# A change to a kernel

A Trainium2 kernel in raw Bass. Each change is traced through the code before it is run; then its result is given, and at the end why.

## The inputs

From the reference program:

~~~python
kernel_name = 'mk_decoder_postln_d1_seqx_r2_1c31dc'
~~~

The reference program's inputs, by name, type and shape:

~~~text
x: float32 [8, 512, 512]
ctx_1024: float32 [8, 512, 512]
L0_attn_qn_w: float32 [512]
L0_attn_qn_b: float32 [512]
L0_attn_q_w: float32 [512, 512]
L0_attn_q_b: float32 [512]
L0_attn_kvn_w: float32 [512]
L0_attn_kvn_b: float32 [512]
L0_attn_kv_w: float32 [512, 1024]
L0_attn_kv_b: float32 [1024]
L0_attn_out_w: float32 [512, 512]
L0_attn_out_b: float32 [512]
L0_attn_ln_w: float32 [32]
L0_attn_ln_b: float32 [32]
L0_attn_rh_w: float32 [512, 1]
L0_attn_rh_b: float32 [1]
L0_xattn_Wq: float32 [512, 512]
L0_xattn_Wk: float32 [512, 512]
L0_xattn_Wv: float32 [512, 512]
L0_ffn_cn_w1: float32 [512, 512]
L0_ffn_cn_b1: float32 [512]
L0_ffn_cn_w2: float32 [512, 256]
L0_ffn_cn_b2: float32 [256]
L0_ffn_cn_w3: float32 [256, 128]
L0_ffn_cn_b3: float32 [128]
L0_ffn_cn_w4: float32 [128, 1]
L0_ffn_cn_b4: float32 [1]
L0_ffn_gc_w1: float32 [512, 256]
L0_ffn_gc_b1: float32 [256]
L0_ffn_gc_w2: float32 [256, 128]
L0_ffn_gc_b2: float32 [128]
L0_ffn_gc_w3: float32 [128, 1]
L0_ffn_gc_b3: float32 [1]
L0_ffn_adaptive_range: float32 [1]
~~~

## The kernel

This version passes the check below. Parts that the changes do not touch are left out, as marked.

~~~python
from contextlib import ExitStack
import numpy as np
import concourse.bass as bass
from concourse import mybir
F32 = mybir.dt.float32
F32R = mybir.dt.float32r
ACT = mybir.ActivationFunctionType
ALU = mybir.AluOpType
AX_X = mybir.AxisListType.X
P = 128
B, S, D = 8, 512, 512
T = S // P
K = D // P
H, HD = 16, 32
G = 4
HG = H // G
GQ = HG * HD
EPS = 1e-5
DVE_STEPS, POOL_STEPS = 55, 40
QS_DONE = tuple(T * HG * min(i + 1, 14) // 14 for i in range(16))
KS_DONE = tuple(T * HG * min(i, 12) // 12 for i in range(16))
PROJECT_DONE = (3, 5, 6, 8, 10, 11, 13, 15, 16, 16, 16, 16, 16, 16, 16, 16)
WEIGH_AT = (5, 8, 11, 14)
TURN_AT, SAVE_AFTER = (9, 11), (2, 4, 7, 9)
OUT_AT, ADD_AFTER, OUT_BANK = (10, 12, 15, 15), (11, 13, 15, 15), (1, 1, 0, 1)
Z_AT, Z_HIGH_AT, Z_LOW_AFTER = (13, 13, 14, 14), (13, 13, 15, 15), (13, 14, 15, 15)
MAX_AT, SAVE_MAX_AT = 14, 14
X_NORM_AT, STATS_AFTER, FINAL_AFTER, SHIFT_AFTER = (5, 6, 7, 8), (6, 8, 10, 12), 6, 12
MEAN_AFTER, VAR_AFTER, SQUARE_AT = (0, 1), (3, 4), (1, 2)
TURN_HIGH_AT, TURN_LOW_AFTER = (10, 12), (11, 13)
NORM_AFTER, ATTN_HIGH_AT, ATTN_LOW_AFTER = (15, 15, 0, 1), 2, 3
SIDES = (1, 0)
ROW = 3 * HD
def counts(value):
    return not isinstance(value, int) or value > 0
def in_registers(eng, *values):
    for value in values:
        if not isinstance(value, int):
            eng.compute_val(value)
def rows(dram, b):
    return dram[bass.ds(b, 1)].rearrange("o (t p) d -> p (o t) d", p=P)
class Steps:
    def __init__(self):
        self.base, self.n = 0, 0
    def next(self):
        self.n += 1
        return self.base + self.n
    def loop(self, i, per):
        self.start, self.per = self.base + self.n, per
        self.base, self.n = self.start + i * per, 0
    def end(self, passes):
        assert self.n == self.per, (self.n, self.per)
        self.base, self.n = self.start + passes * self.per, 0
def within(done, i):
    return range(done[i - 1] if i else 0, done[i])
def attention_phase(nc, x, x1, w):
    ctx = ExitStack()
    with ctx:
        def sb(name, shape, dt=F32):
            return ctx.enter_context(nc.sbuf_tensor("a_" + name, shape, dt))
        def sem(name):
            return ctx.enter_context(nc.semaphore("a_" + name))
        w_hi = sb("w_hi", [P, K, G, 3 * GQ], F32R)
        w_lo = sb("w_lo", [P, K, G, 3 * GQ], F32R)
        wo_hi = sb("wo_hi", [P, K, D], F32R)
        wo_lo = sb("wo_lo", [P, K, D], F32R)
        qkv_bias = sb("qkv_bias", [P, G, 3 * GQ])
        out_bias = sb("out_bias", [P, D])
        rh_w = sb("rh_w", [P, D])
        rh_b = sb("rh_b", [P, 1])
        head_w = sb("head_w", [P, HD])
        head_b = sb("head_b", [P, HD])
        norm_wb = sb("norm_wb", [P, 4, K])
        cos = sb("cos", [P, T, HD // 2])
        sin = sb("sin", [P, T, HD // 2])
        ident = sb("ident", [P, P])
        ones = sb("ones", [P, HD])
        minus_half = sb("minus_half", [P, T * HG])
        z = sb("z", [P, T, D])
        stats = sb("stats", [P, T, 6])
        moments = sb("moments", [P, T, 2])
        rstd_x = sb("rstd_x", [P, T])
        shift_x = sb("shift_x", [P, T])
        per_step = sb("per_step", [P, T])
        eps_next = sb("eps_next", [P, T])
        eps_now = sb("eps_now", [P, T])
        zT_hi = sb("zT_hi", [P, K, S], F32R)
        zT_lo = sb("zT_lo", [P, K, S], F32R)
        qk = sb("qk", [P, T, 2 * HG, HD])
        v = sb("v", [P, G, T, GQ])
        turn = sb("turn", [P, 2, T * HG * HD])
        n = sb("n", [P, 2, T * HG, HD])
        mean = sb("mean", [P, 2, T * HG])
        rstd = sb("rstd", [P, 2, T * HG])
        nT_hi = sb("nT_hi", [P, 2, S], F32R)
        nT_lo = sb("nT_lo", [P, 2, S], F32R)
        stack = sb("stack", [P, 2, 2 * HG, S], F32R)
        neg_max = sb("neg_max", [P, T, ROW + HG])
        probs = sb("probs", [P, 2, HG, S])
        inverse = sb("inverse", [P, S])
        attnT_hi = sb("attnT_hi", [P, G, S], F32R)
        attnT_lo = sb("attnT_lo", [P, G, S], F32R)
        y = sb("y", [P, T, D])
        raw_kv = probs[:, :, :, :].rearrange("p a b c -> p (a b c)").rearrange(
            "p (k c g n) -> p k c g n", k=K, c=2, g=G)
        raw_q = v[:, :, :, :].rearrange("p a b c -> p (a b c)").rearrange("p (k g n) -> p k g n", k=K, g=G)
        raw_out = raw_kv[:, 0:2].rearrange("p k c g n -> p (k c g n)").rearrange("p (k n) -> p k n", k=K)
        def ps(name):
            return ctx.enter_context(nc.psum_tensor("a_" + name, [P, S], F32))
        bank_max = [ps("max0"), ps("max1")]
        bank_exp = [ps("exp0"), ps("exp1")]
        bank_o, bank_sum = ps("o"), ps("sum")
        bank_t = [ps("t0"), ps("t1")]
        load, load_w, load_out = sem("load"), sem("load_w"), sem("load_out")
        const_done, bias_mm, w_high, w_low = sem("const_done"), sem("bias_mm"), sem("w_high"), sem("w_low")
        out_high, split_done = sem("out_high"), sem("split_done")
        x_in, xvar_done, xrstd_done = sem("x_in"), sem("xvar_done"), sem("xrstd_done")
        xshift_done, z_done = sem("xshift_done"), sem("z_done")
        zT_done, zhi_done, zlo_done = sem("zT_done"), sem("zhi_done"), sem("zlo_done")
        qkv_done, qkv_saved = sem("qkv_done"), sem("qkv_saved")
        turned, mean_done, centred, squared = sem("turned"), sem("mean_done"), sem("centred"), sem("squared")
        var_done, n_done = sem("var_done"), sem("n_done")
        nT_done, nThi_done, nTlo_done = sem("nT_done"), sem("nThi_done"), sem("nTlo_done")
        stacked = [sem("stacked%d" % h) for h in range(HG)]
        score_done, max_done = sem("score_done"), sem("max_done")
        maxrow_done, maxrow_saved = sem("maxrow_done"), sem("maxrow_saved")
        keyscore_done, exp_done, pv_done = sem("keyscore_done"), sem("exp_done"), sem("pv_done")
        attn_done, attn_high, attnT_done = sem("attn_done"), sem("attn_high"), sem("attnT_done")
        out_done, y_in, y_biased, y_sum, x1_out = sem("out_done"), sem("y_in"), sem("y_biased"), sem("y_sum"), sem("x1_out")
        dve_step, pool_step = sem("dve_step"), sem("pool_step")
        loads_w = [(raw_q[:, k], w["q_w"].rearrange("(k p) (g n) -> p k g n", p=P, n=GQ)[:, k]) for k in range(K)]
        loads_w += [(raw_kv[:, k, c], w["kv_w"].rearrange("(k p) (c g n) -> p k c g n", p=P, c=2, n=GQ)[:, k, c])
                    for k in range(K) for c in range(2)]
        loads = [(norm_wb[:, :, :], w["norm_wb"])]
        loads += [(qkv_bias[:, :, 0:GQ], w["q_b"].rearrange("(g n) -> g n", g=G).partition_broadcast(P))]
        loads += [(qkv_bias[:, :, (c + 1) * GQ:(c + 2) * GQ],
                   w["kv_b"].rearrange("(c g n) -> c g n", c=2, g=G)[c].partition_broadcast(P)) for c in range(2)]
        loads += [(out_bias[:, :], w["out_b"].partition_broadcast(P)),
                  (rh_w[:, :], w["rh_w"].rearrange("n o -> (n o)").partition_broadcast(P)),
                  (rh_b[:, :], w["rh_b"].partition_broadcast(P))]
        loads += [(head_w[:, :], w["ln_w"].partition_broadcast(P)), (head_b[:, :], w["ln_b"].partition_broadcast(P))]
        loads += [(cos[:, :, :], w["cos"].rearrange("(t p) i -> p t i", p=P)),
                  (sin[:, :, :], w["sin"].rearrange("(t p) i -> p t i", p=P))]
        block = ctx.enter_context(nc.Block())
        def run(eng, unit, steps=None, per=0):
            unit(0, 0, 4, False)
            with eng.Fori(0, B - 2) as b:
                if steps:
                    steps.loop(b, per)
                for g in range(1, G):
                    unit(b, g, 4, True)
                unit(b + 1, 0, 4, True)
            if steps:
                steps.end(B - 2)
            for g in range(1, G):
                unit(B - 2, g, 4, False)
            for g in range(G):
                unit(B - 1, g, G - 1 - g, False)
        @block.sync
        def _(sp):
            def regroup(U, par):
                if counts(U - 1):
                    sp.wait_ge(keyscore_done, T * HG * (U - 1))
                sp.wait_ge(nTlo_done, 2 * U + 2)
                for h in range(HG):
                    src = slice(h * HD, (h + 1) * HD)
                    for j, c, parts in ((h, 0, (nT_hi, nT_lo, nT_hi)), (HG + h, 1, (nT_hi, nT_hi, nT_lo))):
                        for r, part in enumerate(parts):
                            sp.dma_start(stack[r * HD:(r + 1) * HD, par, j, :].bitcast(F32), part[src, c, :].bitcast(F32)).then_inc(stacked[h], 16)
            def unit(b, g, left, more):
                if left >= 2:
                    regroup(G * b + g + 2, g % 2)
                if g == 0 and counts(b):
                    sp.wait_ge(y_sum, T * (b + 1))
                    sp.dma_start(rows(x1, b - 1), y[:, :, :]).then_inc(x1_out, 16)
                if g == 1:
                    if counts(b):
                        sp.wait_ge(x1_out, 16 * b)
                    sp.dma_start(y[:, :, :], rows(x, b)).then_inc(y_in, 16)
                    if more:
                        sp.wait_ge(zT_done, T * (b + 2))
                        sp.dma_start(z[:, :, :], rows(x, b + 2)).then_inc(x_in, 16)
            sp.dma_start(z[:, :, :], rows(x, 0)).then_inc(x_in, 16)
            for dst, src in loads:
                sp.dma_start(dst, src).then_inc(load, 16)
            for dst, src in loads_w:
                sp.dma_start(dst, src).then_inc(load_w, 16)
            sp.wait_ge(zT_done, T)
            sp.dma_start(z[:, :, :], rows(x, 1)).then_inc(x_in, 16)
            sp.wait_ge(w_low, 2 * K)
            sp.wait_ge(bias_mm, 1)
            sp.dma_start(raw_out, w["out_w"].rearrange("(k p) n -> p k n", p=P)).then_inc(load_out, 16)
            regroup(0, 0)
            regroup(1, 1)
            run(sp, unit)
            sp.wait_ge(y_sum, T * (B + 1))
            sp.dma_start(rows(x1, B - 1), y[:, :, :]).then_inc(x1_out, 16)
            sp.wait_ge(x1_out, 16 * B)
        @block.gpsimd
        def _(pool):
            steps = Steps()
            nc.gpsimd.memset(ident[:, :], 0.0).then_inc(pool_step, 1)
            pool.wait_ge(pool_step, steps.next())
            nc.gpsimd.affine_select(out=ident[:, :], in_=ident[:, :], compare_op=ALU.not_equal, fill=1.0,
                                    base=0, pattern=[[-1, P]], channel_multiplier=1).then_inc(const_done, 1)
            nc.gpsimd.memset(ones[:, :], 1.0).then_inc(const_done, 1)
            nc.gpsimd.memset(neg_max[:, :, :], 0.0).then_inc(const_done, 1)
            nc.gpsimd.memset(minus_half[:, :], -0.5).then_inc(pool_step, 1)
            pool.wait_ge(pool_step, steps.next())
            def x_rstd(b):
                pool.wait_ge(xvar_done, b + 1)
                nc.gpsimd.tensor_tensor(rstd_x[:, :], rstd_x[:, :], minus_half[:, 0:T], ALU.pow).then_inc(xrstd_done, 1)
# ... lines 213 to 233 left out
            def wide(a):
                return a.unsqueeze(2).broadcast_to((P, T * HG, HD))
            def centre(U, s):
                c = SIDES[s]
                pool.wait_ge(mean_done, 2 * U + s + 1)
                nc.gpsimd.tensor_tensor(n[:, c], n[:, c], wide(mean[:, c]), ALU.subtract).then_inc(centred, 1)
# ... lines 240 to 253 left out
            def add_bias(b, t):
                pool.wait_ge(y_in, 16 * (b + 1))
                nc.gpsimd.tensor_tensor(y[:, t, :], y[:, t, :], out_bias[:, :], ALU.add).then_inc(y_biased, 1)
            def unit(b, g, left, more):
                U = G * b + g
# ... lines 259 to 290 left out
        def _(dve):
# ... lines 292 to 312 left out
                in_registers(dve, step)
                dve.wait_ge(split_done, 1)
                dve.wait_ge(dve_step, step)
            def x_final(b):
                for t in range(T):
                    last = nc.vector.bn_aggr(moments[:, t, :], stats[:, t, :])
                last.then_inc(dve_step, 1)
                dve.wait_ge(dve_step, steps.next())
                if counts(b):
                    dve.wait_ge(z_done, T * b)
                nc.vector.tensor_scalar(rstd_x[:, :], moments[:, :, 1], 1.0, EPS, ALU.mult, ALU.add).then_inc(xvar_done, 1)
                nc.vector.tensor_scalar(per_step[:, :], per_step[:, :], rh_b[:, 0:1], 0.01, ALU.add, ALU.mult).then_inc(dve_step, 1)
                dve.wait_ge(dve_step, steps.next())
                nc.vector.tensor_scalar(per_step[:, :], per_step[:, :], 0.5, 2.0, ALU.max, ALU.min).then_inc(dve_step, 1)
                dve.wait_ge(dve_step, steps.next())
                nc.vector.tensor_tensor(per_step[:, :], per_step[:, :], per_step[:, :], ALU.mult).then_inc(dve_step, 1)
                dve.wait_ge(dve_step, steps.next())
                nc.vector.reciprocal(per_step[:, :], per_step[:, :]).then_inc(dve_step, 1)
                dve.wait_ge(dve_step, steps.next())
                nc.vector.tensor_scalar(eps_next[:, :], per_step[:, :], EPS, None, ALU.mult).then_inc(dve_step, 1)
                dve.wait_ge(dve_step, steps.next())
            def x_shift(b):
                dve.wait_ge(xrstd_done, b + 1)
                nc.vector.scalar_tensor_tensor(shift_x[:, :], moments[:, :, 0], -1.0, rstd_x[:, :], ALU.mult,
                                               ALU.mult).then_inc(xshift_done, 1)
            def z_low(b, t):
                at = slice(t * P, (t + 1) * P)
                dve.wait_ge(zhi_done, T * b + t + 1)
                nc.vector.tensor_tensor(zT_lo[:, :, at], bank_t[t % 2][:, :].rearrange("p (k n) -> p k n", k=K),
                                        zT_hi[:, :, at].bitcast(F32), ALU.subtract).then_inc(zlo_done, 1)
            def save_qkv(U, g, t):
                dve.wait_ge(qkv_done, T * U + t + 1)
                if t == 0:
                    if counts(U):
                        dve.wait_ge(turned, 2 * U)
                bank = bank_t[t % 2]
                nc.vector.tensor_tensor(qk[:, t].rearrange("p h i -> p (h i)"), bank[:, 0:2 * GQ],
                                        qkv_bias[:, g, 0:2 * GQ], ALU.add)
                nc.vector.tensor_tensor(v[:, g, t, :], bank[:, 2 * GQ:3 * GQ],
                                        qkv_bias[:, g, 2 * GQ:3 * GQ], ALU.add).then_inc(qkv_saved, 1)
            def head_mean(U, s):
                c = SIDES[s]
                dve.wait_ge(turned, 2 * U + s + 1)
                nc.vector.tensor_reduce(mean[:, c], n[:, c], AX_X, ALU.add).then_inc(dve_step, 1)
                dve.wait_ge(dve_step, steps.next())
                nc.vector.tensor_scalar(mean[:, c], mean[:, c], 1.0 / HD, None, ALU.mult).then_inc(mean_done, 1)
            def head_var(U, s, first_of_batch):
                c = SIDES[s]
                if first_of_batch and s == 0:
                    nc.vector.tensor_copy(eps_now[:, :], eps_next[:, :]).then_inc(dve_step, 1)
                    dve.wait_ge(dve_step, steps.next())
                dve.wait_ge(squared, 2 * U + s + 1)
                nc.vector.tensor_reduce(rstd[:, c], turn[:, c, :].rearrange("p (n i) -> p n i", i=HD), AX_X, ALU.add).then_inc(dve_step, 1)
                dve.wait_ge(dve_step, steps.next())
                var = rstd[:, c].rearrange("p (t h) -> p t h", t=T)
                nc.vector.scalar_tensor_tensor(var, var, 1.0 / HD, eps_now[:, :].unsqueeze(2).broadcast_to((P, T, HG)),
                                               ALU.mult, ALU.add).then_inc(var_done, 1)
            def turn_low(U, s, bank):
                c = SIDES[s]
                dve.wait_ge(nThi_done, 2 * U + s + 1)
                nc.vector.tensor_tensor(nT_lo[:, c, :], bank[:, :], nT_hi[:, c, :].bitcast(F32),
                                        ALU.subtract).then_inc(nTlo_done, 1)
            def row_max(U, i):
                h, t = divmod(i, T)
                dve.wait_ge(score_done, T * HG * U + i + 1)
                if i == 0:
                    if counts(U):
                        dve.wait_ge(maxrow_done, U)
                nc.vector.tensor_reduce(neg_max[:, t, ROW + h:ROW + h + 1], bank_max[i % 2][:, :], AX_X, ALU.max,
                                        negate=True).then_inc(max_done, 1)
            def normalise(W, c):
                at = slice(c * P, (c + 1) * P)
                if c == 0:
                    dve.wait_ge(pv_done, T * W + T)
                nc.vector.reciprocal(inverse[:, at], bank_sum[:, at]).then_inc(dve_step, 1)
                dve.wait_ge(dve_step, steps.next())
                last = nc.vector.tensor_tensor(bank_o[:, at], bank_o[:, at], inverse[:, at], ALU.mult)
                if c < T - 1:
                    last.then_inc(dve_step, 1)
                    dve.wait_ge(dve_step, steps.next())
                else:
                    last.then_inc(attn_done, 1)
            def attn_low(W, g):
                dve.wait_ge(attn_high, W + 1)
                nc.vector.tensor_tensor(attnT_lo[:, g, :], bank_o[:, :], attnT_hi[:, g, :].bitcast(F32),
                                        ALU.subtract).then_inc(attnT_done, 1)
            def add_out(b, t):
                dve.wait_ge(y_biased, T * b + t + 1)
                dve.wait_ge(out_done, T * b + t + 1)
                nc.vector.tensor_tensor(y[:, t, :], bank_t[OUT_BANK[t]][:, :], y[:, t, :],
                                        ALU.add).then_inc(y_sum, 1)
            def unit(b, g, left, more):
                U = G * b + g
                for i in range(T * HG):
                    if left >= 1:
                        for m in within(QS_DONE, i):
                            row_max(U + 1, m)
                    for c in range(T):
                        if i == NORM_AFTER[c] and i < 8 and counts(U):
                            normalise(U - 1, c)
                    if i == ATTN_LOW_AFTER and counts(U):
                        attn_low(U - 1, (g - 1) % G)
                    for s in range(2):
                        if left >= 2 and i == MEAN_AFTER[s]:
                            head_mean(U + 2, s)
                        if left >= 2 and i == VAR_AFTER[s]:
                            head_var(U + 2, s, g == 2)
                    if left >= 3 and i in SAVE_AFTER:
                        save_qkv(U + 3, (g + 3) % G, SAVE_AFTER.index(i))
                    for s in range(2):
                        if left >= 2 and i == TURN_LOW_AFTER[s]:
                            turn_low(U + 2, s, bank_t[0 if g == 0 else s])
                    if g == 2 and more and i in STATS_AFTER:
                        x_stats(b + 2, STATS_AFTER.index(i))
                    if g == 3 and more and i == FINAL_AFTER:
                        x_final(b + 2)
                    if g == 3 and more and i == SHIFT_AFTER:
                        x_shift(b + 2)
                    for t in range(2):
                        if g == 0 and counts(b) and i == ADD_AFTER[t]:
                            add_out(b - 1, t)
                    for t in range(T):
                        if g == 0 and left == 4 and i == Z_LOW_AFTER[t]:
                            z_low(b + 1, t)
                    for t in range(2, T):
                        if g == 0 and counts(b) and i == ADD_AFTER[t]:
                            add_out(b - 1, t)
                    for c in range(T):
                        if i == NORM_AFTER[c] and i >= 8:
                            normalise(U, c)
            for t in range(T):
                x_stats(0, t)
            x_final(0)
            x_shift(0)
            for t in range(T):
                z_low(0, t)
            dve.wait_ge(load_w, 16 * len(loads_w))
            for k in range(K):
                dve.wait_ge(w_high, 2 * k + 1)
                nc.vector.scalar_tensor_tensor(w_lo[:, k, :, 0:GQ], raw_q[:, k], norm_wb[:, 0, k:k + 1],
                                               w_hi[:, k, :, 0:GQ].bitcast(F32), ALU.mult, ALU.subtract).then_inc(w_low, 1)
                dve.wait_ge(w_high, 2 * k + 2)
                for c in range(2):
                    at = slice((c + 1) * GQ, (c + 2) * GQ)
                    last = nc.vector.scalar_tensor_tensor(w_lo[:, k, :, at], raw_kv[:, k, c], norm_wb[:, 1, k:k + 1],
                                                          w_hi[:, k, :, at].bitcast(F32), ALU.mult, ALU.subtract)
                last.then_inc(w_low, 1)
            dve.wait_ge(bias_mm, 1)
            for g in range(G):
                bank = (bank_max + [bank_o, bank_sum])[g]
                last = nc.vector.tensor_tensor(qkv_bias[:, g, :], qkv_bias[:, g, :], bank[:, 0:3 * GQ], ALU.add)
            last.then_inc(dve_step, 1)
            dve.wait_ge(dve_step, steps.next())
            for t in range(T):
                save_qkv(0, 0, t)
            for s in range(2):
                head_mean(0, s)
            for t in range(T):
                save_qkv(1, 1, t)
            for s in range(2):
                head_var(0, s, True)
            for t in range(T):
                x_stats(1, t)
            x_final(1)
            for s in range(2):
                turn_low(0, s, bank_t[s])
            for s in range(2):
                head_mean(1, s)
            for t in range(T):
                save_qkv(2, 2, t)
            dve.wait_ge(out_high, 1)
            nc.vector.tensor_tensor(wo_lo[:, :, :], raw_out, wo_hi[:, :, :].bitcast(F32), ALU.subtract).then_inc(w_low, 1)
            x_shift(1)
            for i in range(T * HG):
                row_max(0, i)
                if i in (5, 7):
                    head_var(1, i // 6, False)
            for s in range(2):
                turn_low(1, s, bank_t[s])
            run(dve, unit, steps, DVE_STEPS)
            for c in range(2, T):
                normalise(G * B - 1, c)
            attn_low(G * B - 1, G - 1)
            for t in range(T):
                add_out(B - 1, t)
        @block.scalar
        def _(act):
            def x_norm(b, t):
                act.wait_ge(xshift_done, b + 1)
                nc.scalar.activation(z[:, t, :], z[:, t, :], ACT.Identity, bias=shift_x[:, t:t + 1],
                                     scale=rstd_x[:, t:t + 1]).then_inc(z_done, 1)
            def z_high(b, t):
                at = slice(t * P, (t + 1) * P)
                act.wait_ge(zT_done, T * b + t + 1)
                if counts(G * T * b):
                    act.wait_ge(qkv_done, G * T * b)
                nc.scalar.activation(zT_hi[:, :, at], bank_t[t % 2][:, :].rearrange("p (k n) -> p k n", k=K),
                                     ACT.Copy).then_inc(zhi_done, 1)
            def square(U, s):
                c = SIDES[s]
                act.wait_ge(centred, 2 * U + s + 1)
                nc.scalar.activation(turn[:, c, :], n[:, c].rearrange("p n i -> p (n i)"), ACT.Square).then_inc(squared, 1)
            def turn_high(U, s, bank):
                c = SIDES[s]
                act.wait_ge(nT_done, 2 * U + s + 1)
                if s == 0 and counts(U):
                    for h in range(HG):
                        act.wait_ge(stacked[h], 6 * 16 * U)
                nc.scalar.activation(nT_hi[:, c, :], bank[:, :], ACT.Copy).then_inc(nThi_done, 1)
            def save_max(U, par):
                act.wait_ge(maxrow_done, U + 1)
                nc.scalar.activation(stack[ROW:ROW + HG, par, 0:HG, :],
                                     bank_max[1][ROW:ROW + HG, :].unsqueeze(1).broadcast_to((HG, HG, S)),
                                     ACT.Copy).then_inc(maxrow_saved, 1)
            def exps(U, i):
                kt, h = divmod(i, HG)
                if h == 0 and counts(T * U + kt - 1):
                    act.wait_ge(pv_done, T * U + kt - 1)
                act.wait_ge(keyscore_done, T * HG * U + i + 1)
                nc.scalar.activation(probs[:, kt % 2, h, :], bank_exp[i % 2][:, :], ACT.Exp,
                                     scale=float(1.0 / np.sqrt(np.float32(HD)))).then_inc(exp_done, 1)
            def attn_hi(W, g):
                act.wait_ge(attn_done, W + 1)
                if g == 0 and counts(W):
                    act.wait_ge(out_done, W)
                nc.scalar.activation(attnT_hi[:, g, :], bank_o[:, :], ACT.Copy).then_inc(attn_high, 1)
            def unit(b, g, left, more):
                U = G * b + g
                for i in range(T * HG):
                    for m in within(KS_DONE, i):
                        exps(U, m)
                    if i == ATTN_HIGH_AT and counts(U):
                        attn_hi(U - 1, (g - 1) % G)
                    for s in range(2):
                        if left >= 2 and i == SQUARE_AT[s]:
                            square(U + 2, s)
                        if left >= 2 and i == TURN_HIGH_AT[s]:
                            turn_high(U + 2, s, bank_t[0 if g == 0 else s])
                    for t in range(T):
                        if g == 0 and left == 4 and i == X_NORM_AT[t]:
                            x_norm(b + 1, t)
                        if g == 0 and left == 4 and i == Z_HIGH_AT[t]:
                            z_high(b + 1, t)
                    if i == SAVE_MAX_AT and left >= 1:
                        save_max(U + 1, (g + 1) % 2)
            act.wait_ge(load, 16 * len(loads))
            for t in range(T):
                x_norm(0, t)
            for t in range(T):
                z_high(0, t)
            act.wait_ge(load_w, 16 * len(loads_w))
            for k in range(K):
                nc.scalar.activation(w_hi[:, k, :, 0:GQ], raw_q[:, k], ACT.Copy, scale=norm_wb[:, 0, k:k + 1]).then_inc(w_high, 1)
                for c in range(2):
                    at = slice((c + 1) * GQ, (c + 2) * GQ)
                    last = nc.scalar.activation(w_hi[:, k, :, at], raw_kv[:, k, c], ACT.Copy, scale=norm_wb[:, 1, k:k + 1])
                last.then_inc(w_high, 1)
            for s in range(2):
                square(0, s)
            for s in range(2):
                turn_high(0, s, bank_t[s])
            act.wait_ge(load_out, 16)
            nc.scalar.activation(wo_hi[:, :, :], raw_out, ACT.Copy).then_inc(out_high, 1)
            for s in range(2):
                square(1, s)
            act.wait_ge(split_done, 1)
            save_max(0, 0)
            for s in range(2):
                turn_high(1, s, bank_t[s])
            run(act, unit)
            attn_hi(G * B - 1, G - 1)
        @block.tensor
        def _(pe):
            mm = nc.tensor.matmul
            pe.wait_ge(const_done, 3)
            def transpose_z(b, t):
                pe.wait_ge(z_done, T * b + t + 1)
                for k in range(K):
                    last = nc.tensor.transpose(bank_t[t % 2][:, k * P:(k + 1) * P], z[:, t, k * P:(k + 1) * P], ident[:, :])
                last.then_inc(zT_done, 1)
            def project(U, g, t, k):
                at = slice(t * P, (t + 1) * P)
                bank = bank_t[t % 2][:, 0:3 * GQ]
                mm(bank, zT_hi[:, k, at], w_hi[:, k, g, :], start=k == 0, stop=False)
                mm(bank, zT_hi[:, k, at], w_lo[:, k, g, :], start=False, stop=False)
                last = mm(bank, zT_lo[:, k, at], w_hi[:, k, g, :], start=False, stop=k == K - 1)
                if k == K - 1:
                    last.then_inc(qkv_done, 1)
            def turn_heads(U, s, bank):
                c = SIDES[s]
                pe.wait_ge(n_done, 2 * U + s + 1)
                for t in range(T):
                    last = nc.tensor.transpose(bank[:, t * P:(t + 1) * P],
                                               n[:, c, t * HG:(t + 1) * HG, :].rearrange("p h i -> p (h i)"), ident[:, :])
                last.then_inc(nT_done, 1)
            def query_scores(U, par, i):
                h, t = divmod(i, T)
                if t == 0:
                    pe.wait_ge(stacked[h], 6 * 16 * (U + 1))
                if i == 1 and counts(U):
                    pe.wait_ge(maxrow_saved, U)
                if i >= 2:
                    pe.wait_ge(max_done, T * HG * U + i - 1)
                mm(bank_max[i % 2][:, :], stack[0:ROW, par, h, t * P:(t + 1) * P], stack[0:ROW, par, HG + h, :],
                   start=True, stop=True).then_inc(score_done, 1)
            def transpose_max(U):
                pe.wait_ge(max_done, T * HG * (U + 1))
                for t in range(T):
                    last = nc.tensor.transpose(bank_max[1][0:ROW + HG, t * P:(t + 1) * P], neg_max[:, t, :], ident[:, :])
                last.then_inc(maxrow_done, 1)
            def key_scores(U, par, i):
                kt, h = divmod(i, HG)
                if i == 0:
                    pe.wait_ge(maxrow_saved, U + 1)
                if counts(T * HG * U + i - 1):
                    pe.wait_ge(exp_done, T * HG * U + i - 1)
                mm(bank_exp[i % 2][:, :], stack[0:ROW + HG, par, HG + h, kt * P:(kt + 1) * P],
                   stack[0:ROW + HG, par, h, :], start=True, stop=True).then_inc(keyscore_done, 1)
            def weigh(U, g, kt):
                pe.wait_ge(exp_done, T * HG * U + HG * (kt + 1))
                if kt == 0 and counts(U):
                    pe.wait_ge(attnT_done, U)
                for bank, sums in ((bank_o, False), (bank_sum, True)):
                    for h in range(HG):
                        at = slice(h * HD, (h + 1) * HD)
                        last = mm(bank[at, :], ones[:, :] if sums else v[:, g, kt, at], probs[:, kt % 2, h, :],
                                  start=kt == 0, stop=kt == T - 1, tile_position=(0, h * HD))
                last.then_inc(pv_done, 1)
            def project_out(b, t):
                at = slice(t * P, (t + 1) * P)
                bank = bank_t[OUT_BANK[t]]
                for g in range(G):
                    mm(bank[:, :], attnT_hi[:, g, at], wo_hi[:, g, :], start=g == 0, stop=False)
                    mm(bank[:, :], attnT_hi[:, g, at], wo_lo[:, g, :], start=False, stop=False)
                    last = mm(bank[:, :], attnT_lo[:, g, at], wo_hi[:, g, :], start=False, stop=g == G - 1)
                last.then_inc(out_done, 1)
            def project_item(b, g, left, m):
                U = G * b + g
                t, k = divmod(m, K)
                if k == 0:
                    if t >= 2:
                        pe.wait_ge(qkv_saved, T * (U + 3) + t - 1)
                    elif g == 1:
                        if t == 0:
                            pe.wait_ge(zlo_done, T * (b + 2))
                        if counts(b):
                            pe.wait_ge(y_sum, T * b + 3 + t)
                    else:
                        pe.wait_ge(nTlo_done, 2 * (U + 1) + t + 1)
                project(U + 3, (g + 3) % G, t, k)
            def turn_item(b, g, left, s):
                U = G * b + g
                if g == 0 and s == 1:
                    pe.wait_ge(nTlo_done, 2 * (U + 2) + 1)
                elif left >= 3:
                    pe.wait_ge(qkv_saved, T * (U + 3) + 3 + s)
                else:
                    pe.wait_ge(y_sum, T * b + 3 + s)
                turn_heads(U + 2, s, bank_t[0 if g == 0 else s])
            def out_item(b, left, t):
                U = G * b
                if t == 0:
                    pe.wait_ge(attnT_done, U)
                    pe.wait_ge(qkv_saved, T * (U + 3) + 4)
                elif t == 1:
                    pe.wait_ge(y_sum, T * b + 1)
                elif left == 4:
                    pe.wait_ge(zlo_done, T * (b + 1) + t + 1)
                elif t == 2:
                    pe.wait_ge(nTlo_done, 2 * (U + 2) + 2)
                else:
                    pe.wait_ge(y_sum, T * b + 2)
                project_out(b - 1, t)
            def z_item(b, t):
                U = G * b
                if t == 0:
                    pe.wait_ge(nTlo_done, 2 * (U + 2) + 2)
                elif t >= 2:
                    pe.wait_ge(zlo_done, T * (b + 1) + t - 1)
                elif counts(b):
                    pe.wait_ge(y_sum, T * b + 2)
                else:
                    pe.wait_ge(qkv_saved, T * (U + 3) + 4)
                transpose_z(b + 1, t)
            def unit(b, g, left, more):
                U = G * b + g
                for i in range(T * HG):
                    if left >= 1:
                        for m in within(QS_DONE, i):
                            query_scores(U + 1, (g + 1) % 2, m)
                    if left >= 3:
                        for m in within(PROJECT_DONE, i):
                            project_item(b, g, left, m)
                    for m in within(KS_DONE, i):
                        key_scores(U, g % 2, m)
                    if i in WEIGH_AT:
                        weigh(U, g, WEIGH_AT.index(i))
                    if i == MAX_AT and left >= 1:
                        transpose_max(U + 1)
                    for s in range(2):
                        if left >= 2 and i == TURN_AT[s]:
                            turn_item(b, g, left, s)
                    for t in range(T):
                        if g == 0 and left == 4 and i == Z_AT[t]:
                            z_item(b, t)
                    for t in range(T):
                        if g == 0 and counts(b) and i == OUT_AT[t]:
                            out_item(b, left, t)
            for t in range(T):
                if t >= 2:
                    pe.wait_ge(zlo_done, t - 1)
                transpose_z(0, t)
            pe.wait_ge(load, 16 * len(loads))
            pe.wait_ge(load_w, 16 * len(loads_w))
            for g in range(G):
                bank = (bank_max + [bank_o, bank_sum])[g]
                for c in range(3):
                    for k in range(K):
                        src = raw_q[:, k, g, :] if c == 0 else raw_kv[:, k, c - 1, g, :]
                        row = 2 if c == 0 else 3
                        last = mm(bank[:, c * GQ:(c + 1) * GQ], norm_wb[:, row, k:k + 1].broadcast_to((P, P)), src,
                                  start=k == 0, stop=k == K - 1)
            last.then_inc(bias_mm, 1)
            pe.wait_ge(w_low, 2 * K)
            pe.wait_ge(zlo_done, T)
# ... lines 738 to 763 left out
R_DVE_STEPS = 4
R_STAGES = [
# ... lines 766 to 779 left out
def retention_phase(nc, x1, ctx_in, x2, w):
    with ExitStack() as ctx:
        def sb(name, shape, dt=F32):
            return ctx.enter_context(nc.sbuf_tensor("r_" + name, shape, dt))
        def sem(name):
            return ctx.enter_context(nc.semaphore("r_" + name))
# ... lines 786 to 805 left out
        def ps(name):
            return ctx.enter_context(nc.psum_tensor("r_" + name, [P, S], F32))
# ... lines 808 to 826 left out
        def a_batch(do, b, par, nxt=True):
            ages = {"now": (b, par), "next": (b + 1, 1 - par) if nxt else None}
            for name, age, arg in R_STAGES:
                if ages[age] is not None and name in do:
                    do[name](*ages[age], arg)
        def run(eng, do, split_weights, steps=None, per=0):
            for name, age, arg in R_STAGES:
                if age == "next" and name in do:
                    do[name](0, 0, arg)
            split_weights()
            with eng.Fori(0, B // 2 - 1) as i:
                if steps:
                    steps.loop(i, per)
                a_batch(do, 2 * i, 0)
                a_batch(do, 2 * i + 1, 1)
            if steps:
                steps.end(B // 2 - 1)
            a_batch(do, B - 2, 0)
            a_batch(do, B - 1, 1, False)
        @block.sync
        def _(sp):
            def load_in(b, par, pairs):
                if counts(16 * pairs):
                    sp.wait_ge(x2_out[par], 16 * pairs)
                sp.dma_start(xn[:, par], rows(x1, b)).then_inc(x_in[par], 16)
                if counts(2 * T * b):
                    sp.wait_ge(t_done, 2 * T * b)
                sp.dma_start(cn[:, :, :], rows(ctx_in, b)).then_inc(c_in, 16)
            def store(b, par):
                sp.wait_ge(y_sum, T * b + T)
                sp.dma_start(rows(x2, b), xn[:, par]).then_inc(x2_out[par], 16)
# ... lines 858 to 882 left out
            def x_rstd(b, par, _):
                pool.wait_ge(xvar_done, b + 1)
                nc.gpsimd.tensor_tensor(rstd[:, :], rstd[:, :], minus_half[:, :], ALU.pow).then_inc(xrstd_done, 1)
            def rotate(b, par, j):
                a = part[:, j % 2]
                pool.wait_ge(products, 4 * b + j + 1)
                nc.gpsimd.tensor_tensor(a[:, 0], a[:, 0], a[:, 1], ALU.subtract)
                nc.gpsimd.tensor_tensor(a[:, 2], a[:, 2], a[:, 3], ALU.add).then_inc(turned_kq, 1)
# ... lines 891 to 908 left out
            def normalise_x(b, par, _):
                dve.wait_ge(xrstd_done, b + 1)
                for t in range(T):
                    nc.vector.tensor_scalar(xn[:, par, t, :], xn[:, par, t, :], moments[:, t, 0:1], rstd[:, t:t + 1],
                                            ALU.subtract, ALU.mult).then_inc(x_done, 1)
            def turned(b, par, arg):
                m, t = arg
                at = slice(t * P, (t + 1) * P)
                dve.wait_ge(t_hi, 2 * T * b + T * m + t + 1)
                nc.vector.tensor_tensor(inT_lo[:, m, :, at], bank_in[m][t][:, :].rearrange("p (k n) -> p k n", k=K),
                                        inT_hi[:, m, :, at].bitcast(F32), ALU.subtract).then_inc(t_lo, 1)
# ... lines 920 to 931 left out
            def kq_low(b, par, j):
                m, half = divmod(j, 2)
                dve.wait_ge(kq_hi_done, 4 * b + j + 1)
                for i in range(2):
                    last = nc.vector.tensor_tensor(kq_lo[:, m, 2 * i + half, :], part[:, half, 2 * i],
                                                   kq_hi[:, m, 2 * i + half, :].bitcast(F32), ALU.subtract)
                last.then_inc(kq_lo_done, 1)
            def v_low(b, par, t):
                dve.wait_ge(v_hi_done, T * b + t + 1)
                nc.vector.tensor_tensor(v_lo[:, t, :], bank_t[t % 2][:, :], v_hi[:, t, :].bitcast(F32),
                                        ALU.subtract).then_inc(v_lo_done, 1)
# ... lines 943 to 951 left out
            def scores_low(b, par, mt):
                n = S - mt * P
                dve.wait_ge(s_hi_done, T * b + mt + 1)
                nc.vector.tensor_tensor(s_lo[:, mt, S - n:S], part[:, mt % 2, 0, 0:n],
                                        s_hi[:, mt, S - n:S].bitcast(F32), ALU.subtract).then_inc(s_lo_done, 1)
            def add_out(b, par, t):
                dve.wait_ge(y_done, T * b + t + 1)
                nc.vector.tensor_tensor(xn[:, par, t, :], bank_s[t % 2][:, :], xn[:, par, t, :], ALU.add).then_inc(y_sum, 1)
# ... lines 960 to 996 left out
            def v_high(b, par, t):
                act.wait_ge(v_done, T * b + t + 1)
                if counts(b):
                    act.wait_ge(y_done, T * b)
                nc.scalar.activation(v_hi[:, t, :], bank_t[t % 2][:, :], ACT.Copy).then_inc(v_hi_done, 1)
            def scores_high(b, par, mt):
                n = S - mt * P
                act.wait_ge(s_masked, T * b + mt + 1)
                nc.scalar.activation(s_hi[:, mt, S - n:S], part[:, mt % 2, 0, 0:n], ACT.Copy).then_inc(s_hi_done, 1)
# ... lines 1006 to 1017 left out
        def _(pe):
            mm = nc.tensor.matmul
            def three(bank, a_hi, a_lo, b_hi, b_lo, first, last):
                mm(bank, a_hi, b_hi, start=first, stop=False)
                mm(bank, a_hi, b_lo, start=False, stop=False)
                return mm(bank, a_lo, b_hi, start=False, stop=last)
# ... lines 1024 to 1063 left out
            def scores(b, par, mt):
                l0 = min(mt * P, S // 2)
                at = slice(mt * P, (mt + 1) * P)
                if mt == 0:
# ... lines 1068 to 1094 left out
CYCLES = 3
F_DVE_STEPS = 36
STAGES = [
# ... lines 1098 to 1113 left out
    ("l3_out", "run", 2), ("z", "run", 2), ("l2", "new", (0, 2)), ("l2", "new", (0, 3)), ("y_norm", "old", 0),
    ("normalise", "next", 0), ("couple", "run", 2), ("l2_out", "new", 0), ("gate", "new", 2),
    ("scale", "run", 0)]
def coupling_phase(nc, x2, x3, out, w):
    with ExitStack() as ctx:
        def sb(name, shape, dt=F32):
            return ctx.enter_context(nc.sbuf_tensor("f_" + name, shape, dt))
        def sem(name):
            return ctx.enter_context(nc.semaphore("f_" + name))
# ... lines 1123 to 1154 left out
        def ps(name):
            return ctx.enter_context(nc.psum_tensor("f_" + name, [P, S], F32))
# ... lines 1157 to 1184 left out
        def a_pass(do, **ages):
            for name, age, arg in STAGES:
                if ages.get(age) is not None and name in do:
                    do[name](*ages[age], arg)
        def run_all(eng, do, prepare, steps=None, per=0):
            def two(b):
                return {"run": (b, 1), "new": (b + 1, 0), "next": (b + 2, 1), "old": (b - 1, 0)}, \
                       {"run": (b + 1, 0), "new": (b + 2, 1), "next": (b + 3, 0), "old": (b, 1)}
            if "load" in do:
                do["load"](0, 0, 0)
            if "normalise" in do:
                do["normalise"](0, 0, 0)
            prepare()
            a_pass(do, new=(0, 0), next=(1, 1))
# ... lines 1199 to 1213 left out
            def load_x(b):
                in_registers(sp, T * b, 16 * b)
                if counts(b):
                    sp.wait_ge(t_done, T * b)
                    sp.wait_ge(x_out, 16 * b)
                sp.dma_start(xn[:, :, :], rows(x2, b)).then_inc(x_in, 16)
            def store_x(b):
                sp.wait_ge(x_done, T * b + T)
                sp.dma_start(rows(x3, b), xn[:, :, :]).then_inc(x_out, 16)
            def reload_x(b):
                in_registers(sp, 16 * (b + 1), b)
                sp.wait_ge(x_out, 16 * (b + 1))
                if counts(b):
                    sp.wait_ge(yvar_done, b)
                sp.dma_start(xf[:, :, :], rows(x3, b)).then_inc(xf_in, 16)
            def store_y(b):
                sp.wait_ge(y_done, T * b + T)
                sp.dma_start(rows(out, b), y[:, :, :]).then_inc(y_out, 16)
# ... lines 1232 to 1257 left out
            def load_x(b, par, _):
                pool.wait_ge(xvar_done, b + 1)
                nc.gpsimd.tensor_tensor(rstd[:, :], rstd[:, :], minus_half[:, :], ALU.pow).then_inc(xrstd_done, 1)
# ... lines 1261 to 1269 left out
            def y_moments(b, par, _):
                pool.wait_ge(yvar_done, b + 1)
                nc.gpsimd.tensor_tensor(yrstd[:, :], yrstd[:, :], minus_half[:, :], ALU.pow).then_inc(yrstd_done, 1)
            run_all(pool, {"load": load_x, "mix": mix, "y_moments": y_moments}, lambda: None)
        @block.vector
        def _(dve):
            steps = Steps()
            def lower(lo, a, hi):
                return nc.vector.tensor_tensor(lo, a, hi.bitcast(F32), ALU.subtract)
            def split(hi, lo, a):
                nc.vector.tensor_copy(hi, a).then_inc(dve_step, 1)
                dve.wait_ge(dve_step, steps.next())
                return lower(lo, a, hi)
# ... lines 1283 to 1292 left out
            def load_x(b, par, _):
                dve.wait_ge(x_in, 16 * (b + 1))
                for t in range(T):
                    last = nc.vector.bn_stats(stats[:, t, :], xn[:, t, :])
                last.then_inc(dve_step, 1)
                moments_of(stats, moments, rstd, xvar_done)
            def normalise(b, par, _):
                dve.wait_ge(xrstd_done, b + 1)
                for t in range(T):
                    nc.vector.tensor_scalar(xn[:, t, :], xn[:, t, :], moments[:, t, 0:1], rstd[:, t:t + 1],
                                            ALU.subtract, ALU.mult).then_inc(x_done, 1)
# ... lines 1304 to 1314 left out
            def first_out(b, par, j):
                dve.wait_ge(first_hi, K * b + j + 1)
                lower(h1_lo[:, par, j, :], full1[:, j % 2, :], h1_hi[:, par, j, :]).then_inc(first_lo, 1)
            def gate(b, par, step):
                if step == 2:
                    dve.wait_ge(g_act, 3 * b + 3)
                    nc.vector.tensor_scalar(base[:, par:par + 1], gtanh[:, :], derived[:, 3:4], 0.1, ALU.mult, ALU.add).then_inc(base_done, 1)
# ... lines 1322 to 1334 left out
            def mixed_out(b, par, arg):
                c, j = arg
                dve.wait_ge(mix_hi, 2 * K * b + K * (c - 1) + j + 1)
                lower(h1_lo[:, par, j, :], full_mix[:, j % 2, :], h1_hi[:, par, j, :]).then_inc(mix_lo, 1)
            def l2_out(b, par, c):
                for m in range(2):
                    dve.wait_ge(l2_hi, 2 * (CYCLES * b + c) + m + 1)
                    lower(h2_lo[:, m, :], full2[:, m, :], h2_hi[:, m, :]).then_inc(l2_lo, 1)
            def l3_out(b, par, c):
                dve.wait_ge(l3_hi, CYCLES * b + c + 1)
                lower(h3_lo[:, :], full3[:, :], h3_hi[:, :]).then_inc(l3_lo, 1)
# ... lines 1346 to 1387 left out
            def shift_y(b, par, _):
                dve.wait_ge(yrstd_done, b + 1)
                nc.vector.scalar_tensor_tensor(yshift[:, :], ymoments[:, :, 0], -1.0, yrstd[:, :], ALU.mult, ALU.mult).then_inc(yshift_done, 1)
# ... lines 1391 to 1405 left out
            run_all(dve, {"load": load_x, "turned": turned, "first_out": first_out, "gate": gate, "mix": mix,
                          "mixed": mixed_out, "l2_out": l2_out, "l3_out": l3_out, "couple": couple,
                          "scale": take_scale, "y": add_twist, "normalise": normalise, "y_norm": shift_y}, split_weights, steps, F_DVE_STEPS)
        @block.scalar
        def _(act):
            def turned(b, par, t):
                at = slice(t * P, (t + 1) * P)
                act.wait_ge(t_done, T * b + t + 1)
                if counts(K * (b - 1)):
                    act.wait_ge(second_done, K * (b - 1))
                nc.scalar.activation(xT_hi[:, par, :, at], bank_w[t % 3][:, :].rearrange("p (k n) -> p k n", k=K),
                                     ACT.Copy).then_inc(t_hi, 1)
            def gelu(full, hi, bank, bias):
                nc.scalar.activation(full, bank, ACT.Gelu, bias=biases[:, bias:bias + 1])
                return nc.scalar.activation(hi, bank, ACT.Gelu, bias=biases[:, bias:bias + 1])
# ... lines 1421 to 1431 left out
            def second_out(b, par, j):
                act.wait_ge(second_done, K * b + j + 1)
                if counts(2 * K * (b - 1)):
                    act.wait_ge(product_done, 2 * K * (b - 1))
                nc.scalar.activation(tw[:, par, j, :], bank_w[(T + K + j) % 3][:, :], ACT.Copy).then_inc(second_saved, 1)
# ... lines 1437 to 1468 left out
            def l3_out(b, par, c):
                act.wait_ge(l3_done, CYCLES * b + c + 1)
                if counts(CYCLES * b + c):
                    act.wait_ge(l3_lo, CYCLES * b + c)
                    act.wait_ge(z_done, CYCLES * b + c)
                gelu(full3[:, :], h3_hi[:, :], bank_3[:, :], 6).then_inc(l3_hi, 1)
            def couple(b, par, c):
                act.wait_ge(z_done, CYCLES * b + c + 1)
                if counts(CYCLES * b + c):
                    act.wait_ge(coupled, CYCLES * b + c)
                nc.scalar.activation(coupling[:, :], bank_z[:, :], ACT.Tanh, bias=derived[:, 0:1], scale=0.5).then_inc(tanh_done, 1)
# ... lines 1480 to 1486 left out
            def y_norm(b, par, _):
                act.wait_ge(yshift_done, b + 1)
                for t in range(T):
                    nc.scalar.activation(y[:, t, :], y[:, t, :], ACT.Identity, bias=yshift[:, t:t + 1],
                                         scale=yrstd[:, t:t + 1]).then_inc(y_done, 1)
# ... lines 1492 to 1495 left out
        def _(pe):
            mm = nc.tensor.matmul
            TWIST = (K + 1, 3, 0, K)
            def three(bank, a_hi, a_lo, b_hi, b_lo, first, last):
                mm(bank, a_hi, b_hi, start=first, stop=False)
                mm(bank, a_lo, b_hi, start=False, stop=False)
                return mm(bank, a_hi, b_lo, start=False, stop=last)
# ... lines 1503 to 1522 left out
            def second(b, par, j):
                pe.wait_ge(first_saved, K * b + min(j + 2, K))
                if j == 3:
                    pe.wait_ge(second_saved, K * b + 1)
# ... lines 1527 to 1588 left out
def decoder_layer(nc, x, ctx_in, x1, x2, out, attn, xattn, ffn):
    attention_phase(nc, x, x1, attn)
    retention_phase(nc, x1, ctx_in, x2, xattn)
    coupling_phase(nc, x2, x1, out, ffn)
# ... lines 1593 to 1610 left out
def decay_table():
    ahead = np.arange(S)[None, :] - np.arange(P)[:, None]
    return np.where(ahead >= 0, 0.96875 ** np.maximum(ahead, 0).astype(np.float64), 0.0).astype(np.float32)
def kernel(**inputs):
# ... lines 1615 to 1618 left out
    def dram(name, a):
        arrays[name] = np.ascontiguousarray(a)
        return nc.dram_tensor(name, arrays[name].shape, mybir.dt.from_np(arrays[name].dtype), kind="ExternalInput").ap()
    def given(prefix, names):
        return {n: dram(prefix + n, np.asarray(inputs[prefix + n])) for n in names.split()}
    def by_partition(prefix, names):
        return np.concatenate([np.asarray(inputs[prefix + n]).reshape(-1, P) for n in names.split()]).T
# ... lines 1626 to 1635 left out
    x1 = nc.dram_tensor("x1", (B, S, D), F32, kind="Internal").ap()
    x2 = nc.dram_tensor("x2", (B, S, D), F32, kind="Internal").ap()
    out = nc.dram_tensor("out", (B, S, D), F32, kind="ExternalOutput").ap()
# ... lines 1639 to 1641 left out
~~~

## The check

Each version is built for the chip and then run in the instruction-level simulator with its race detector on. The run must end, and the outputs must be finite and agree with the reference within bounds. A version can fail by a data race, a semaphore race, a deadlock, NaN or inf, wrong values, a read of memory that it has not written, or a refusal by the build. The simulator fills memory that was never written with NaN and refuses most reads of bytes that still belong to an earlier tile.

## Change 1, to the kernel above

~~~diff
--- before.py
+++ after.py
@@ -17,18 +17,18 @@
 GQ = HG * HD
 EPS = 1e-5
 DVE_STEPS, POOL_STEPS = 55, 40
-QS_DONE = tuple(T * HG * min(i + 1, 14) // 14 for i in range(16))
-KS_DONE = tuple(T * HG * min(i, 12) // 12 for i in range(16))
-PROJECT_DONE = (3, 5, 6, 8, 10, 11, 13, 15, 16, 16, 16, 16, 16, 16, 16, 16)
-WEIGH_AT = (5, 8, 11, 14)
-TURN_AT, SAVE_AFTER = (9, 11), (2, 4, 7, 9)
-OUT_AT, ADD_AFTER, OUT_BANK = (10, 12, 15, 15), (11, 13, 15, 15), (1, 1, 0, 1)
+KS_DONE = tuple(8 * min(i + 1, 10) // 5 for i in range(16))
+QS_DONE = tuple(8 * max(min(i - 4, 10), 0) // 5 for i in range(16))
+PROJECT_DONE = (3, 5, 7, 8, 9, 11, 12, 13, 15, 16, 16, 16, 16, 16, 16, 16)
+WEIGH_AT = (4, 6, 9, 11)
+TURN_AT, SAVE_AFTER = (10, 12), (2, 4, 7, 10)
+OUT_AT, ADD_AFTER, OUT_BANK = (11, 12, 15, 15), (12, 13, 15, 15), (1, 1, 0, 1)
 Z_AT, Z_HIGH_AT, Z_LOW_AFTER = (13, 13, 14, 14), (13, 13, 15, 15), (13, 14, 15, 15)
-MAX_AT, SAVE_MAX_AT = 14, 14
-X_NORM_AT, STATS_AFTER, FINAL_AFTER, SHIFT_AFTER = (5, 6, 7, 8), (6, 8, 10, 12), 6, 12
+MAX_AT, SAVE_MAX_AT = 15, 15
+X_NORM_AT, STATS_AFTER, FINAL_AFTER, SHIFT_AFTER = (10, 10, 11, 11), (0, 1, 2, 3), 3, 12
 MEAN_AFTER, VAR_AFTER, SQUARE_AT = (0, 1), (3, 4), (1, 2)
 TURN_HIGH_AT, TURN_LOW_AFTER = (10, 12), (11, 13)
-NORM_AFTER, ATTN_HIGH_AT, ATTN_LOW_AFTER = (15, 15, 0, 1), 2, 3
+NORM_AFTER, ATTN_HIGH_AT, ATTN_LOW_AFTER = (12, 13, 15, 0), 1, 1
 SIDES = (1, 0)
 ROW = 3 * HD
 def counts(value):
@@ -490,8 +490,7 @@
             for s in range(2):
                 turn_low(1, s, bank_t[s])
             run(dve, unit, steps, DVE_STEPS)
-            for c in range(2, T):
-                normalise(G * B - 1, c)
+            normalise(G * B - 1, T - 1)
             attn_low(G * B - 1, G - 1)
             for t in range(T):
                 add_out(B - 1, t)
@@ -548,13 +547,13 @@
                             square(U + 2, s)
                         if left >= 2 and i == TURN_HIGH_AT[s]:
                             turn_high(U + 2, s, bank_t[0 if g == 0 else s])
+                    if i == SAVE_MAX_AT and left >= 1:
+                        save_max(U + 1, (g + 1) % 2)
                     for t in range(T):
                         if g == 0 and left == 4 and i == X_NORM_AT[t]:
                             x_norm(b + 1, t)
                         if g == 0 and left == 4 and i == Z_HIGH_AT[t]:
                             z_high(b + 1, t)
-                    if i == SAVE_MAX_AT and left >= 1:
-                        save_max(U + 1, (g + 1) % 2)
             act.wait_ge(load, 16 * len(loads))
             for t in range(T):
                 x_norm(0, t)
~~~

### Trace

1. Hunk 1: tables only. `KS_DONE` becomes 1,3,4,6,8,9,11,12,14,16,16…; `QS_DONE` 0,0,0,0,0,1,3,4,6,8,9,11,12,14,16,16. Project, weigh, turn, save, out, add, max, x_norm, stats, final, normalise and attention positions move (bank_t, bank_max, bank_o, bank_sum, inverse, stack, z). Hunk 2: the tail normalises only c = 3. Hunk 3: `save_max` moves ahead of x_norm and z_high within an i.

2. Do the new tuples still reach every item? Both score tuples end at 16, and `within` covers 0..15 once. `PROJECT_DONE` also ends at 16. Each count is preserved.

3. Key scores against exps and weigh. Key m waits for exps 0..m-2. At PE i = 4 keys 6 and 7 issue, then weigh 0 needs exps 0..3. Exp 8 waits `pv_done` 4U+1, met by weigh 0 at i = 4; key 10, at i = 6, needs exps through 8, so weigh 0 precedes it. Exp 12 needs 4U+2, met by weigh 1 at i = 6; key 14 is at i = 9. Weigh 2 at 9 needs exps 0..11 and weigh 3 at 11 needs all; both have their keys issued. No cycle. The probs slot reuse keeps its waits in `if h == 0 and counts(T * U + kt - 1):`.

4. Normalise. Positions 12, 13, 15 are `i >= 8`, so c = 0, 1, 2 act on U; c = 3 at i = 0 acts on U-1. c = 0 waits `pv_done` 4U+4, and weigh 3 is at PE i = 11. Does anything at PE before i = 11 need DVE i = 12? Out 0 at PE i = 11 comes after weigh and needs save t = 3 at DVE i = 10. No. For `attn_done`, c = 3 increments at DVE i = 0 and ACT's attn_hi at i = 1 waits for it; attn_low at DVE i = 1 waits `attn_high`. ACT has only exps 0..2 before that, whose keys are at PE i ≤ 1. PE's weigh 0 of the next unit waits `attnT_done` U at i = 4, so bank_o and bank_sum are not rewritten under DVE or ACT.

5. Step count. c = 0..2 takes two steps each, c = 3 takes one: 7 per unit before and after. A loop pass has four c = 3 calls of the previous unit and twelve others, so `DVE_STEPS` keeps its 28 from normalise. In unit 0 c = 3 is skipped by `counts(U)`; the tail runs it for unit 31, where c = 2 already ran at i = 15. Hunk 2 matches.

6. Projection and save. t = 0 is complete at PE i = 1, saved at DVE i = 2; t = 1 complete at 3, saved at 4; t = 2 complete at 6, saved at 7; t = 3 complete at 9, saved at 10. Item 8 (PE i = 4) waits for save 0; item 12 (i = 7) waits for save 1. Both come earlier on DVE. Does save 0 overwrite v still read by weigh? It writes group g-1, last read by weigh(U-1); DVE waited its `pv_done` in normalise. Closed.

7. bank_t in g = 0. PE order: turn 0 (10, bank 0), out 0 (11, bank 1), turn 1 (12, bank 0), out 1 (12, bank 1), z 0 and 1 (13), z 2 and 3 (14), out 2 and 3 (15). That is the order for which the waits were written. Turn 1 waits turn_low 0, at DVE 11; out 1 waits `y_sum` from add_out 0, at DVE 12, which needs out 0 at PE 11. z 0 waits turn_low 1, at DVE 13, fed by turn_high 1 at ACT 12. z 1 waits add_out 1, at DVE 13 ahead of z_low 0. z 3 waits z_low 1, at DVE 14.

8. Are query scores a hidden cycle there? DVE i = 13 starts with row_max 12 and 13, whose matmuls head PE i = 13, ahead of z; they need maxima only through row 11, done at DVE i = 12. At i = 14 rows 14 and 15 behave alike. PE i = 12 starts with query 11, before turn 1, so row_max 11 precedes add_out 0 safely.

9. Hunk 3. PE i = 15: transpose_max, then out 2, 3. transpose_max needs all maxima, at DVE i = 14. ACT i = 15 does save_max, then z_high 2 and 3; DVE then does z_low 2 and 3; out 2 and 3 wait `zlo_done`. The old order, with save_max last, would also have been acyclic, and the new one is. The stack rows written belong to slot (U+1)%2, last read by key_scores(U-1), which precede transpose_max on PE; the Trainium skill states matmuls complete in program order. Query 1 waits `maxrow_saved` before reusing bank_max[1], and key 0 of unit U+1 waits it too.

10. Regroup. SP writes slot U%2 once `keyscore_done` reaches 16(U+1) and `nTlo_done` 2(U+2)+2, DVE i = 13. Queries of the next unit read data regrouped one unit earlier. turn_high waits `stacked`. Unchanged and sufficient.

11. x_norm at ACT 10, 11 waits `xshift_done` b+2, from g = 3 earlier; z is transposed at PE 13, 14 after `z_done`.

12. Most of x_stats is left out, with its scratch output if any. Should it be inverse, the new slots 0..3 follow normalise c = 3 with head_mean's `dve_step` wait between, and precede c = 0 at 12 with head_var's `dve_step` wait at i = 4 between. Should it be a buffer ACT or GpSimd touches at i = 0..3, such as turn, there could be a race; nothing printed shows this. GpSimd's unit is also left out; x_rstd has DVE i = 3 to 12 of g = 3, a longer window than before.

13. Weighing: tables, counts and waits all fit, and no fault was found. The riskiest access is the split normalise writing bank_o, closed by `dve.wait_ge(pv_done, T * W + T)` before it and `pe.wait_ge(attnT_done, U)` after it. The residual doubt is the unseen x_stats scratch and the GpSimd order. The forecast is a pass.

Verdict before the run: it passes the check (chance of passing: 79 in 100).

### Result

The version passed the check. It also gave the right result on a Trainium2 chip.

## Why change 1 passed

A near version deadlocked:

~~~text
DeadlockException: Deadlock detected!
simulate(): machine quiescent with 7 timeline(s) still parked — deadlock:
  Core 0: PE waits for DVE, DVE waits for PE.
  The program has branches, so an instruction said to be still to come may never run.
  Core 0: PE is stuck at I-5178 (RegisterAlu, just before kernel.py:590): a_y_sum (Sem145) is 5 and must be >= 6. DVE I-2153 (TensorTensor, kernel.py:402) adds 1 on each pass of its loop, and DVE is stuck in that loop at I-2179; 11 more instructions would add to it.
[cut]
~~~

From that version to this one:

~~~diff
--- before.py
+++ after.py
@@ -23,5 +23,5 @@
 WEIGH_AT = (4, 6, 9, 11)
 TURN_AT, SAVE_AFTER = (10, 12), (2, 4, 7, 10)
-OUT_AT, ADD_AFTER, OUT_BANK = (11, 13, 15, 15), (12, 13, 15, 15), (1, 1, 0, 1)
+OUT_AT, ADD_AFTER, OUT_BANK = (11, 12, 15, 15), (12, 13, 15, 15), (1, 1, 0, 1)
 Z_AT, Z_HIGH_AT, Z_LOW_AFTER = (13, 13, 14, 14), (13, 13, 15, 15), (13, 14, 15, 15)
 MAX_AT, SAVE_MAX_AT = 15, 15
~~~

The tightest place is the order of the output projections and the z transposes on TensorE when `g == 0`. Within one `i` the PE unit runs its `Z_AT` loop before its `OUT_AT` loop. `z_item` for t = 1 waits `pe.wait_ge(y_sum, T * b + 2)`, because `bank_t[1]` must first be emptied by `add_out(b - 1, 1)`. That add in turn waits `out_done`, raised by `project_out(b - 1, 1)`.

With `OUT_AT = (11, 12, 15, 15)`, out 1 is issued at i = 12 and z 1 at i = 13, so the add can run. It is `ADD_AFTER` 13 on DVE, placed before that pass's `z_low`.

The near version has `OUT_AT = (11, 13, 15, 15)`. There z 1 comes first at i = 13 and waits for a sum whose matmul stands behind it on the same queue. At b = 1 the wait needs 6, and the message says `a_y_sum` "is 5 and must be >= 6", with PE and DVE waiting on each other. Counted through the listing, line 590 of that version is the transpose in `transpose_z`, and of the waits on `y_sum` ahead of it only z 1's asks for `T * b + 2`, so the parked wait is z 1's. Line 402 is the add in `add_out`; the printed part of the message does not name the line at which DVE is parked, but the next add due there is `add_out(0, 1)`, which waits `out_done`.

The rule comes from the code: an in-order engine must issue out 1 before any wait that depends on it.

The trace in hindsight. Step 7 decided it: it lists out 1 at 12 ahead of z 0 and 1 at 13, and has "z 1 waits add_out 1". Recounting the tuples, the 7 DVE steps per unit from normalise, the projection and save positions and the waits agrees with the code. 

Step 13 named the normalise writes to `bank_o` as riskiest; the near run shows the out 1 and z 1 order to be a tighter place. Steps 12 and 13 left a doubt over the left-out body of `x_stats` and the GpSimd unit. The pass settles those doubts for the simulator, and the chip run gave the right result.

To carry over. When position tables of an in-order engine are retuned, compare entries that share one index, using the order of the loops inside the unit, and check that no wait stands ahead of the matmul that its semaphore depends on through another engine.
